# Transformer blocks: softcap, plain, differential and scan attention, with feed-forward layers

A Trainium2 kernel in raw Bass, and a series of changes to it. Each change is traced through the code, then its result is given.

The kernel runs its layers as phases over the activations `m.x` in SBUF; each phase has its own semaphores and closes with an all-engine barrier. In `attention`, `pipelined` gives every engine that calls it 24 steps per trip over 4 trips, two groups of four heads each, and an operation with lag L handles step u in slot u + L. On the plain path `row_piece` computes score pieces, the vector engine collects their negated row maxima in `nm`, `turn_maxima` transposes them, and three bfloat16 parts go by DMA into extra rows of `q_st`, where they shift every score of a query. The scalar engine exponentiates the scores from banks 0 to 3, `weigh` sums them against V in bank 4, `spread_z` broadcasts the denominators, `normalise` divides, and `project` with `add` puts the result into `m.x`. Hand-counted semaphores, together with each engine's program order, order the reads and writes of the PSUM banks.

## The inputs

The reference program's inputs, by name, type and shape:

~~~text
L0_attn_a_X: float32 [2, 1024, 256]
L0_attn_a_Wq: float32 [256, 512]
L0_attn_a_Wk: float32 [256, 256]
L0_attn_a_Wv: float32 [256, 256]
L0_attn_a_Wo: float32 [512, 256]
L0_attn_b_Wq: float32 [256, 256]
L0_attn_b_Wk: float32 [256, 64]
L0_attn_b_Wv: float32 [256, 64]
L0_attn_b_Wproj: float32 [256, 256]
L0_ffn_W1: float32 [512, 256]
L0_ffn_b1: float32 [512]
L0_ffn_W2: float32 [512, 512]
L0_ffn_b2: float32 [512]
L0_ffn_W3: float32 [256, 512]
L0_ffn_b3: float32 [256]
L1_attn_a_Wq: float32 [256, 512]
L1_attn_a_Wk: float32 [256, 128]
L1_attn_a_Wv: float32 [256, 64]
L1_attn_a_Wo: float32 [256, 256]
L1_attn_a_lq1: float32 [16, 16]
L1_attn_a_lq2: float32 [16, 16]
L1_attn_a_lk1: float32 [16, 16]
L1_attn_a_lk2: float32 [16, 16]
L1_attn_a_rms_w: float32 [16]
L1_attn_b_Wq: float32 [256, 256]
L1_attn_b_Wk: float32 [256, 256]
L1_attn_b_Wv: float32 [256, 256]
L1_attn_b_Wo: float32 [256, 256]
L1_attn_b_Wbeta: float32 [256, 16]
L1_attn_b_ln_w: float32 [16, 16]
L1_attn_b_ln_b: float32 [16, 16]
L1_attn_b_Wg1: float32 [256, 16]
L1_attn_b_Wg2: float32 [16, 256]
L1_attn_b_norm_w: float32 [256]
L1_ffn_gate_W_packed: int32 [2048, 128]
L1_ffn_gate_scales: float32 [2048, 8]
L1_ffn_up_W_packed: int32 [2048, 128]
L1_ffn_up_scales: float32 [2048, 8]
L1_ffn_down_W_packed: int32 [256, 1024]
L1_ffn_down_scales: float32 [256, 64]
~~~

## The kernel

This version passes the check below. Parts that the changes do not touch are left out, as marked.

~~~python
from contextlib import ExitStack
import concourse.bass as bass
import numpy as np
from concourse import mybir
F32 = mybir.dt.float32
BF16 = mybir.dt.bfloat16
I32 = mybir.dt.int32
ALU = mybir.AluOpType
ACT = mybir.ActivationFunctionType
AX = mybir.AxisListType
ds = bass.ds
P = 128
B, T, C = 2, 1024, 256
TOK = B * T
TILES = TOK // P
BT = T // P
KC = C // P
QB = 512
NEG = -1.0e30
class Phase:
    def __init__(self, nc, tag):
        self.nc, self.tag, self.sems, self.stack = nc, tag, [], ExitStack()
    def sem(self, name):
        s = self.nc.alloc_semaphore(name=f"{self.tag}_{name}")
        self.sems.append(s)
        return s
    def sb(self, name, shape, dt=F32):
        return self.stack.enter_context(self.nc.sbuf_tensor(f"{self.tag}_{name}", shape, dt))
    def close(self):
        self.nc.clear_and_free_semaphores(self.sems)
        self.nc.all_engine_barrier()
        self.stack.close()
def load_and_constants(nc, m, x_d):
    ph = Phase(nc, "init")
    x_loaded, filled, made = ph.sem("x_loaded"), ph.sem("filled"), ph.sem("made")
    with nc.Block() as block:
        @block.sync
        def _(sp):
            sp.dma_start(m.x[:], x_d.rearrange("b (t p) c -> p (b t) c", p=P)).then_inc(x_loaded, 16)
            sp.wait_ge(x_loaded, 16)
        @block.gpsimd
        def _(pool):
            pool.memset(m.ident[:], 0.0).then_inc(filled, 1)
            pool.memset(m.later_k[:], 0.0).then_inc(filled, 1)
            pool.memset(m.later_q[:], 0.0).then_inc(filled, 1)
            pool.memset(m.keep[:], 1.0).then_inc(filled, 1)
# ... lines 47 to 56 left out
        def _(dve):
            dve.wait_ge(made, 1)
            dve.tensor_copy(m.ident_b[:], m.ident[:]).then_inc(made, 1)
    ph.close()
def norm_transpose(nc, m, tag, interleave=False):
# ... lines 62 to 68 left out
    with nc.Block() as block:
        @block.vector
        def _(dve):
# ... lines 72 to 78 left out
            dve.wait_ge(root, 1)
            dve.reciprocal(rstd[:], rstd[:]).then_inc(inverse, 1)
            dve.wait_ge(inverse, 1)
            for t in range(TILES):
                dve.tensor_scalar(xn[:, t, :], m.x[:, t, :], mv[:, t, 0:1], rstd[:, t:t + 1],
# ... lines 84 to 88 left out
        def _(act):
            act.wait_ge(var_eps, TILES + 1)
            act.activation(rstd[:], rstd[:], ACT.Sqrt).then_inc(root, 1)
            for q in range(TILES // 4):
                act.wait_ge(turned, 2 * q + 1)
                act.copy(m.xnT[:, 0, q * 512:(q + 1) * 512], m.ps[:, 2 * q, :])
        @block.tensor
        def _(pe):
            for q in range(TILES // 4):
                pe.wait_ge(normed, 4 * q + 4)
                for c in range(KC):
                    for t in range(4):
                        src = xn[:, 4 * q + t, c::2] if interleave else xn[:, 4 * q + t, c * P:(c + 1) * P]
                        last = pe.transpose(m.ps[:, 2 * q + c, t * P:(t + 1) * P], src, m.ident[:])
                    last.then_inc(turned, 1)
# ... lines 104 to 179 left out
        @block.scalar
        def _(act):
            for n in range(len(items)):
                a = n % 2
                act.wait_ge(summed, n + 1)
                act.copy(parts[:, a, 0, :], r[:, a, :]).then_inc(high, 1)
                act.wait_ge(low1, n + 1)
                act.copy(parts[:, a, 1, :], rest[:, a, :]).then_inc(mid, 1)
            if vpad > hd:
                act.wait_ge(padded, 1)
            for t in range(TILES):
                act.wait_ge(v_product, t + 1)
                act.copy(v_sb[:, t, :, 0:hd],
                         m.ps[:, 4 + t % 4, 0:kv * hd].rearrange("p (h d) -> p h d", h=kv)).then_inc(v_copied, 1)
    ph.close()
Q_PARTS = (0, 0, 0, 1, 1, 2)
K_PARTS = (0, 1, 2, 0, 1, 0)
HG = 4
GB = 16 // HG
def pipelined(e, ops, per, iters, lead=8):
    def slot(i, s, end):
        for lag, fn in ops:
            if 0 <= s - lag < end:
                fn(i, s - lag)
    assert max(lag for lag, _ in ops) < lead <= per
    for s in range(lead):
        slot(0, s, per)
    with e.Fori(0, iters - 1) as i:
        for s in range(lead, per + lead):
            slot(i, s, per + lead)
    for s in range(lead, per + max(lag for lag, _ in ops)):
        slot(iters - 1, s, per)
def wait(e, sem, i, each, k):
    if isinstance(i, int):
        if i * each + k > 0:
            e.wait_ge(sem, i * each + k)
    else:
        assert k > 0
        e.wait_ge(sem, i * each + k)
def attention(nc, m, tag, scr, v_sb, wo_d, hd, kv_in_group, q_rows, scale, softcap):
    ph = Phase(nc, tag)
    plain = not softcap
    stacks = 1 if 6 * hd <= 96 else 2
    per = 6 // stacks
    rows = per * hd
    aug = 3 if plain else 0
    ER = 3
    wo = ph.sb("wo", [P, GB, C])
    q_st = ph.sb("q_st", [rows + aug, 2, HG, stacks, T], BF16)
    k_st = ph.sb("k_st", [rows + aug, 2, kv_in_group, stacks, T], BF16)
    v_st = ph.sb("v_st", [P, 2, BT, kv_in_group, 32])
    e = ph.sb("e", [P, ER, HG, QB])
    rz = ph.sb("rz", [P, QB])
    y = ph.sb("y", [P, QB])
    if plain:
        q_row = ph.sb("q_row", [rows, 2, HG, T], BF16)
        k_row = ph.sb("k_row", [rows, 2, T], BF16)
        y_raw = ph.sb("y_raw", [P, QB])
        nm = ph.sb("nm", [P, HG, BT])
        nm_two = ph.sb("nm_two", [P, HG, 2, 4])
        nmT = ph.sb("nmT", [HG * BT, P])
        nmp = ph.sb("nmp", [HG * BT, 3, P], BF16)
        spread = ph.sb("spread", [P, P])
    else:
        ones = ph.sb("ones", [P, 32])
# ... lines 245 to 248 left out
    exped, masked, weighed = ph.sem("exped"), ph.sem("masked"), ph.sem("weighed")
    raw_copied, z_spread = ph.sem("raw_copied"), ph.sem("z_spread")
    inverse, y_scaled, o_ready, o_added = ph.sem("inverse"), ph.sem("y_scaled"), ph.sem("o_ready"), ph.sem("o_added")
    row_scores, row_max, max_turned = ph.sem("row_scores"), ph.sem("row_max"), ph.sem("max_turned")
    max_step, max_staged = ph.sem("max_step"), ph.sem("max_staged")
    steps = [(qb, kt) for qb in range(T // QB) for kt in range((qb + 1) * QB // P)]
    NS, NQ = len(steps), T // QB
    PER, ITERS = 2 * NS, B * GB // 2
    ends = {s: qb for s, (qb, kt) in enumerate(steps) if kt == (qb + 1) * QB // P - 1}
    share = HG // kv_in_group
    N_DMA, SPLIT = 13, 6
    PIECES = 12
    lo_of = lambda qb, kt: max(kt * P - qb * QB, 0)
    def place(u):
        g, s = u // NS, u % NS
        return g, g % 2, s, *steps[s], lo_of(*steps[s])
    def piece(n):
        h, r = n // PIECES, n % PIECES
        if r < 4:
            return h, r, 0, (r + 1) * P, None
        t, c = 4 + (r - 4) // 2, (r - 4) % 2
        return h, t, c * QB, QB if c == 0 else (t - 3) * P, c
    with nc.Block() as block:
        @block.sync
        def _(sp):
            sp.dma_start(wo[:], wo_d.rearrange("(j p) n -> p j n", p=P)).then_inc(wo_loaded, 16)
            def stage(g):
                b, j, par = g // GB, g % GB, g % 2
                tok = slice(b * T, (b + 1) * T)
                for n in range(6):
                    row, st = (n % per) * hd, n // per
                    sp.dma_start(q_st[row:row + hd, par, :, st, :],
                                 scr[Q_PARTS[n], j * HG * hd:(j + 1) * HG * hd, tok]
                                 .rearrange("(h d) t -> d h t", d=hd)).then_inc(staged[par], 16)
                    k0 = q_rows + j * kv_in_group * hd
                    sp.dma_start(k_st[row:row + hd, par, :, st, :],
                                 scr[K_PARTS[n], k0:k0 + kv_in_group * hd, tok]
                                 .rearrange("(h d) t -> d h t", d=hd)).then_inc(staged[par], 16)
                sp.dma_start(v_st[:, par, :, :, :], v_sb[:, b * BT:(b + 1) * BT,
                                                         j * kv_in_group:(j + 1) * kv_in_group, :]).then_inc(staged[par], 16)
            def stage_rows(g):
                b, j, par = g // GB, g % GB, g % 2
                tok = slice(b * T, (b + 1) * T)
                for n in range(6):
                    sp.dma_start(q_row[n * hd:(n + 1) * hd, par, :, :],
                                 scr[Q_PARTS[n], j * HG * hd:(j + 1) * HG * hd, tok]
                                 .rearrange("(h d) t -> d h t", d=hd)).then_inc(row_staged[par], 16)
                    k0 = q_rows + j * hd
                    sp.dma_start(k_row[n * hd:(n + 1) * hd, par, :],
                                 scr[K_PARTS[n], k0:k0 + hd, tok]).then_inc(row_staged[par], 16)
            if plain:
                stage_rows(0)
                stage_rows(1)
            for g in range(B * GB):
                if g >= 2:
                    sp.wait_ge(weighed, (g - 1) * NS)
                stage(g)
                if plain:
                    sp.wait_ge(max_step, SPLIT * (g + 1))
                    for s in range(3):
                        sp.dma_start(q_st[rows + s:rows + s + 1, g % 2, :, 0, :], nmp[:, s, :]).then_inc(max_staged, 16)
                    if g + 2 < B * GB:
                        stage_rows(g + 2)
        @block.tensor
        def _(pe):
            pe.wait_ge(ones_set, 3 if plain else 1)
            pe.wait_ge(wo_loaded, 16)
            def row_piece(k):
                def run(i, u):
                    g, par, s, *_ = place(u)
                    n = 4 * s + k
                    h, t, key, keys, c = piece(n)
                    if n == 0:
                        pe.wait_ge(row_staged[par], i * (12 * 16) + (g // 2 + 1) * 12 * 16)
                    wait(pe, row_max, i, 4 * PER, 4 * u + k - 1)
                    last = pe.matmul(m.ps[:, 5 + k % 2, 0:keys], q_row[:, par, h, t * P:(t + 1) * P],
                                     k_row[:, par, key:key + keys], start=True, stop=True)
                    if c != 0:
                        last = pe.matmul(m.ps[:, 5 + k % 2, keys - P:keys], m.ident_b[:], m.later_k[:],
                                         start=False, stop=True, skip_group_check=True)
                    last.then_inc(row_scores, 1)
                return run
            def turn_maxima(i, u):
                g, par, s, *_ = place(u)
                if s == NS - 1:
                    wait(pe, max_step, i, 2 * SPLIT, g * SPLIT + 1)
                    wait(pe, o_added, i, 4 * NQ, 2 * (g - 1) * NQ + 2)
                    pe.transpose(m.ps[0:HG * BT, 7, 0:P], nm[:].rearrange("p h t -> p (h t)"), m.ident[:]).then_inc(max_turned, 1)
            def scores(p):
                def run(i, u):
                    g, par, s, qb, kt, lo = place(u)
                    if s == 0 and p == 0:
                        pe.wait_ge(staged[par], i * (16 * N_DMA) + (g // 2 + 1) * 16 * N_DMA)
                        if plain:
                            pe.wait_ge(max_staged, i * 96 + (g + 1) * 48)
                    wait(pe, s_read[p], i, PER, u)
                    for h in (2 * p, 2 * p + 1):
                        for st in range(stacks):
                            last = pe.matmul(m.ps[:, h, lo:QB], k_st[:, par, h // share, st, kt * P:(kt + 1) * P],
                                             q_st[:, par, h, st, qb * QB + lo:(qb + 1) * QB],
                                             start=(st == 0), stop=(st == stacks - 1))
                        if plain and kt * P >= qb * QB:
                            last = pe.matmul(m.ps[:, h, lo:lo + P], m.ident_b[:], m.later_q[:],
                                             start=False, stop=True, skip_group_check=True)
                    last.then_inc(s_ready[p], 1)
                return run
            def weigh(i, u):
                g, par, s, qb, kt, lo = place(u)
                wait(pe, exped, i, PER, u + 1)
                if kt * P >= qb * QB and not plain:
                    wait(pe, masked, i, 2 * BT, g * BT + kt + 1)
                if kt == 0:
                    wait(pe, raw_copied if plain else y_scaled, i, 2 * NQ, g * NQ + qb)
                for h in range(HG):
                    last = pe.matmul(m.ps[32 * h:32 * h + 32, 4, lo:QB], v_st[:, par, kt, h // share, :],
                                     e[:, u % ER, h, lo:QB], start=(kt == 0), stop=(s in ends))
                if not plain:
                    for h in range(HG):
                        last = pe.matmul(m.ps[32 * h:32 * h + 32, 5, lo:QB], ones[:], e[:, u % ER, h, lo:QB],
                                         start=(kt == 0), stop=(s in ends))
                last.then_inc(weighed, 1)
            def spread_z(i, u):
                g, par, s, qb, *_ = place(u)
                if s in ends:
                    wait(pe, raw_copied, i, 2 * NQ, g * NQ + qb + 1)
                    wait(pe, o_added, i, 4 * NQ, 2 * (g * NQ + qb))
                    if qb == 0 or g == 0 or not isinstance(i, int):
                        wait(pe, max_step, i, 2 * SPLIT, (g + qb) * SPLIT + 2)
                    pe.matmul(m.ps[:, 7, :], spread[:], y_raw[:], start=True, stop=True).then_inc(z_spread, 1)
            def project(half):
                def run(i, u):
                    g, par, s, qb, *_ = place(u)
                    if s not in ends:
                        return
                    bank = 7 if plain else 6 + half
                    wait(pe, y_scaled, i, 2 * NQ, g * NQ + qb + 1)
                    wait(pe, o_added, i, 4 * NQ, 2 * (g * NQ + qb) + half - (0 if plain else 1))
                    j = (i % 2) * 2 + g if isinstance(i, int) else (i + g // 2) % 2 * 2 + par
                    w = wo[:, j % GB, :] if isinstance(i, int) else wo[:, ds(j, 1), :].rearrange("p o c -> p (o c)")
                    for t in range(2):
                        q = (2 * half + t) * P
                        last = pe.matmul(m.ps[:, bank, t * C:(t + 1) * C], y[:, q:q + P], w, start=True, stop=True)
                    last.then_inc(o_ready, 1)
                return run
            if plain:
                pipelined(pe, [(1, turn_maxima), (0, row_piece(0)), (15, scores(0)), (0, row_piece(1)), (15, scores(1)), (0, row_piece(2)),
                               (17, weigh), (0, row_piece(3)), (18, spread_z),
                               (19, project(0)), (20, project(1))], PER, ITERS, lead=23)
            else:
                pipelined(pe, [(0, scores(0)), (0, scores(1)), (2, weigh), (3, project(0)), (4, project(1))], PER, ITERS)
        @block.scalar
        def _(act):
            def from_scores(i, u):
                g, par, s, qb, kt, lo = place(u)
                wait(act, weighed, i, PER, u - ER + 1)
                for p in range(2):
                    wait(act, s_ready[p], i, PER, u + 1)
                    src, dst = m.ps[:, 2 * p:2 * p + 2, lo:QB], e[:, u % ER, 2 * p:2 * p + 2, lo:QB]
                    if softcap:
                        act.activation(dst, src, ACT.Tanh, scale=scale / softcap).then_inc(s_read[p], 1)
                    else:
                        act.activation(dst, src, ACT.Exp, scale=scale).then_inc(s_read[p], 1)
            def exponential(i, u):
                g, par, s, qb, kt, lo = place(u)
                wait(act, s_read[1], i, PER, u + 1)
                tile = e[:, u % ER, :, lo:QB]
                act.activation(tile, tile, ACT.Exp, scale=softcap).then_inc(exped, 1)
            def signal(i, u):
                wait(act, s_read[1], i, PER, u + 1)
                act.sem_inc(exped, 1)
            def copy_raw(i, u):
                g, par, s, qb, *_ = place(u)
                if s in ends:
                    wait(act, weighed, i, PER, u + 1)
                    wait(act, y_scaled, i, 2 * NQ, g * NQ + qb)
                    act.copy(y_raw[:], m.ps[:, 4, :]).then_inc(raw_copied, 1)
            if plain:
                pipelined(act, [(15, from_scores), (15, signal), (17, copy_raw)], PER, ITERS, lead=23)
            else:
                pipelined(act, [(0, from_scores), (1, exponential)], PER, ITERS)
        @block.gpsimd
        def _(pool):
            if plain:
                pool.memset(k_st[rows:rows + aug, :, :, :, :], 1.0).then_inc(ones_set, 1)
                pool.wait_ge(ones_set, 1)
                pool.memset(spread[:], 0.0).then_inc(ones_set, 1)
                pool.wait_ge(ones_set, 2)
                sel = spread[:].rearrange("p (h r) -> p h r", r=32)
                pool.affine_select(out=sel, in_=sel, compare_op=ALU.not_equal, fill=1.0, base=-16,
                                   pattern=[[-32, HG], [0, 32]], channel_multiplier=1).then_inc(ones_set, 1)
            else:
                pool.memset(ones[:], 1.0).then_inc(ones_set, 1)
                def mask(i, u):
                    g, par, s, qb, kt, lo = place(u)
                    if kt * P >= qb * QB:
                        wait(pool, exped, i, PER, u + 1)
                        tile = e[:, u % ER, :, lo:lo + P]
                        pool.tensor_tensor(tile, tile, m.keep[:, None, :].to_broadcast([P, HG, P]),
                                           ALU.mult).then_inc(masked, 1)
                pipelined(pool, [(1, mask)], PER, ITERS)
        @block.vector
        def _(dve):
            def maxima(i, u):
                g, par, s, *_ = place(u)
                for k in range(4):
                    h, t, key, keys, c = piece(4 * s + k)
                    if 4 * s + k == 0:
                        wait(dve, max_turned, i, 2, g)
                    wait(dve, row_scores, i, 4 * PER, 4 * u + k + 1)
                    dst = nm[:, h, t:t + 1] if c is None else nm_two[:, h, c, t - 4:t - 3]
                    dve.tensor_reduce(dst, m.ps[:, 5 + k % 2, 0:keys], AX.X, ALU.max, negate=True).then_inc(row_max, 1)
            def split_maxima(i, u):
                g, par, s, *_ = place(u)
                if s != NS - 1:
                    return
                step = lambda k: wait(dve, max_step, i, 2 * SPLIT, g * SPLIT + k)
                wait(dve, row_max, i, 4 * PER, 4 * u + 4)
                dve.tensor_tensor(nm[:, :, 4:8], nm_two[:, :, 0, :], nm_two[:, :, 1, :], ALU.min).then_inc(max_step, 1)
                wait(dve, max_staged, i, 96, g * 48)
                wait(dve, max_turned, i, 2, g + 1)
                dve.tensor_copy(nmT[:], m.ps[0:HG * BT, 7, 0:P]).then_inc(max_step, 1)
                step(2)
                dve.tensor_copy(nmp[:, 0, :], nmT[:]).then_inc(max_step, 1)
                step(3)
                dve.tensor_tensor(nmT[:], nmT[:], nmp[:, 0, :], ALU.subtract).then_inc(max_step, 1)
                step(4)
                dve.tensor_copy(nmp[:, 1, :], nmT[:]).then_inc(max_step, 1)
                step(5)
                dve.tensor_tensor(nmp[:, 2, :], nmT[:], nmp[:, 1, :], ALU.subtract).then_inc(max_step, 1)
            def normalise(i, u):
                g, par, s, qb, *_ = place(u)
                if s not in ends:
                    return
                n = g * NQ + qb
                if plain:
                    wait(dve, z_spread, i, 2 * NQ, n + 1)
                else:
                    wait(dve, weighed, i, PER, u + 1)
                dve.reciprocal(rz[:], m.ps[:, 7 if plain else 5, :]).then_inc(inverse, 1)
                wait(dve, inverse, i, 2 * NQ, n + 1)
                wait(dve, o_ready, i, 4 * NQ, 2 * n)
                dve.tensor_tensor(y[:], y_raw[:] if plain else m.ps[:, 4, :], rz[:], ALU.mult).then_inc(y_scaled, 1)
            def add(half):
                def run(i, u):
                    g, par, s, qb, *_ = place(u)
                    if s not in ends:
                        return
                    wait(dve, o_ready, i, 4 * NQ, 2 * (g * NQ + qb) + half + 1)
                    b = (i * 2 + g) // GB if isinstance(i, int) else (i + g // 2) // 2
                    rows_x = m.x[:, ds(b * BT + (qb * 4 + 2 * half), 2), :]
                    dve.tensor_tensor(rows_x, rows_x, m.ps[:, 7 if plain else 6 + half, :]
                                      .rearrange("p (t c) -> p t c", c=C), ALU.add).then_inc(o_added, 1)
                return run
            if plain:
                pipelined(dve, [(0, maxima), (18, normalise), (19, add(0)), (20, add(1)), (0, split_maxima)],
                          PER, ITERS, lead=23)
            else:
                pipelined(dve, [(2, normalise), (3, add(0)), (4, add(1))], PER, ITERS)
    ph.close()
def in_blocks(e, n, body):
    body(0)
    with e.Fori(1, n) as i:
        body(i)
def wait_from(e, sem, i, each, k=0):
    assert k >= 0
    if not isinstance(i, int) or i * each + k > 0:
        e.wait_ge(sem, i * each + k)
def relu_ffn(nc, m, tag, w1_d, b1_d, w2_d, b2_d, w3_d, b3_d):
    ph = Phase(nc, tag)
    H = 512
    HT = H // P
    w1 = ph.sb("w1", [P, KC, H])
    w2 = ph.sb("w2", [P, HT, H])
    w3 = ph.sb("w3", [P, HT, C])
    b1 = ph.sb("b1", [P, HT])
    b2 = ph.sb("b2", [P, HT])
    b3 = ph.sb("b3", [P, C])
    h1 = ph.sb("h1", [P, HT, QB])
    h2 = ph.sb("h2", [P, HT, QB])
# ... lines 528 to 530 left out
    NB = TOK // QB
    with nc.Block() as block:
        @block.sync
        def _(sp):
            sp.dma_start(w1[:], w1_d.rearrange("(k p) n -> p k n", p=P)).then_inc(loaded, 16)
            sp.dma_start(w2[:], w2_d.rearrange("(k p) n -> p k n", p=P)).then_inc(loaded, 16)
            sp.dma_start(w3[:], w3_d.rearrange("(k p) n -> p k n", p=P)).then_inc(loaded, 16)
            sp.dma_start(b1[:], b1_d).then_inc(loaded, 16)
            sp.dma_start(b2[:], b2_d).then_inc(loaded, 16)
            sp.dma_start(b3[:], b3_d.partition_broadcast(P)).then_inc(loaded, 16)
        @block.gpsimd
        def _(pool):
            pool.wait_ge(loaded, 96)
            for t in range(TILES):
                pool.tensor_tensor(m.x[:, t, :], m.x[:, t, :], b3[:], ALU.add).then_inc(b3_added, 1)
# ... lines 546 to 586 left out
        def _(dve):
            dve.wait_ge(b3_added, TILES)
            def block_of(i):
                for t in range(HT):
                    wait_from(dve, p3, i, HT, t + 1)
                    row = m.x[:, ds(i * HT + t, 1), :]
                    dve.tensor_tensor(row, row, m.ps[:, 4 + t:5 + t, 0:C], ALU.add).then_inc(added, 1)
            in_blocks(dve, NB, block_of)
    ph.close()
MLP = 2048
def dequantise(nc, m, a):
# ... lines 598 to 605 left out
    with nc.Block() as block:
# ... lines 607 to 618 left out
        def _(dve):
            dve.wait_ge(loaded, 16 * 27)
            n = 0
            for w in range(3):
                for odd in range(2):
# ... lines 624 to 630 left out
                    dve.wait_ge(step, n + 2)
                    dve.scalar_tensor_tensor(val[:], code[:], 4.0, code[:], ALU.max, ALU.add).then_inc(step, 1)
                    dve.tensor_scalar(half[:], sign[:], -0.125, 0.5, ALU.mult, ALU.add).then_inc(step, 1)
                    dve.wait_ge(step, n + 4)
                    dve.scalar_tensor_tensor(val[:], code[:], 6.0, val[:], ALU.max, ALU.add).then_inc(step, 1)
                    dve.wait_ge(step, n + 5)
                    dve.scalar_tensor_tensor(val[:], code[:], 6.0, val[:], ALU.max, ALU.add).then_inc(step, 1)
                    dve.wait_ge(step, n + 6)
                    dve.scalar_tensor_tensor(val[:], val[:], -16.0, half[:], ALU.add, ALU.mult).then_inc(step, 1)
                    dve.wait_ge(step, n + 7)
                    dve.tensor_tensor(dst, val[:], scale[:, w, :], ALU.mult).then_inc(step, 1)
                    n += 8
    ph.close()
def gated_ffn(nc, m, tag):
    ph = Phase(nc, tag)
    NT, NB = MLP // P, TOK // QB
# ... lines 647 to 650 left out
    with nc.Block() as block:
        @block.tensor
        def _(pe):
            def first(i, n):
                cols = slice(n * P, (n + 1) * P)
                wait_from(pe, gated, i, NT, max(n - 1, 0))
                for w, bank, done in ((m.wg, 0, gate), (m.wu, 2, up)):
                    for k in range(2):
# ... lines 659 to 670 left out
            def block_of(i):
                first(i, 0)
                for n in range(NT):
                    if n + 1 < NT:
                        first(i, n + 1)
                    second(i, n)
            in_blocks(pe, NB, block_of)
        @block.scalar
        def _(act):
            def block_of(i):
                for n in range(NT):
                    wait_from(act, gate, i, NT, n + 1)
                    if n >= 2:
                        wait_from(act, gated, i, NT, n - 1)
                    act.activation(ge[:, n % 2, :], m.ps[:, n % 2, :], ACT.Gelu_apprx_tanh).then_inc(gelued, 1)
            in_blocks(act, NB, block_of)
# ... lines 687 to 701 left out
def diff_attention(nc, m, a, tag, scr, v_sb):
    ph = Phase(nc, tag)
    HD, U = 16, HG * BT
    PER, ITERS = 2 * U, GB
# ... lines 706 to 728 left out
    def place(u):
        b, h, t = (u // U) % 2, (u // BT) % HG, u % BT
        return b, h, t, (t + 1) * P
    with nc.Block() as block:
        @block.sync
        def _(sp):
            for n, name in enumerate(("lq1", "lk1", "lq2", "lk2")):
                sp.dma_start(lv[:, n, :], a[name].partition_broadcast(P)).then_inc(lam_loaded, 16)
            for g in range(2 * GB):
# ... lines 738 to 741 left out
                for n in range(6):
# ... lines 743 to 745 left out
                    sp.dma_start(k_st[n * HD:(n + 1) * HD, b, :, :],
                                 scr[K_PARTS[n], 512 + j * 32:512 + (j + 1) * 32, tok]
                                 .rearrange("(h d) t -> d h t", d=HD)).then_inc(staged[b], 16)
                sp.dma_start(v_st[:, b, :, :], v_sb[:, b * BT:(b + 1) * BT, j, :]).then_inc(staged[b], 16)
        @block.tensor
        def _(pe):
# ... lines 752 to 799 left out
            def softmax(i, u):
                b, h, t, L = place(u)
                wait(act, lowered, i, PER, u + 1)
                wait(act, turned, i, PER, u - 1)
                act.activation(pr[:, u % 2, 0:L], t2[:, u % 2, 0:L], ACT.Exp, bias=low[:, u % 4:u % 4 + 1], scale=-1.0,
                               accum_out=z2[:, u % 4:u % 4 + 1]).then_inc(p_done, 1)
            def copy(i, u):
                b, h, t, L = place(u)
                wait(act, turned, i, PER, u + 1)
                wait(act, valued, i, PER, u - 1)
                bank = 4 + (t % 2 if t < 4 else 0)
                src = m.ps[:, bank, 0:L] if t < 4 else m.ps[:, bank:bank + 2, :].rearrange("p a n -> p (a n)")[:, 0:L]
                act.copy(prT[:, u % 2, 0:L], src).then_inc(copied, 1)
            pipelined(act, [(0, exps), (1, softmax), (2, copy)], PER, ITERS)
        @block.gpsimd
        def _(pool):
            def mask(i, u):
                b, h, t, L = place(u)
                wait(pool, exped, i, 2 * PER, 2 * u + 2)
                tile = e[:, u % 4, 0, t * P:L]
                pool.tensor_tensor(tile, tile, m.later_k[:], ALU.add).then_inc(masked, 1)
            pipelined(pool, [(0, mask)], PER, ITERS)
        @block.vector
        def _(dve):
# ... lines 824 to 835 left out
            dve.wait_ge(lam_step, 5)
            def maxima(i, u):
                b, h, t, L = place(u)
                wait(dve, scored, i, PER, u + 1)
                if t < 4:
                    src = m.ps[:, 2 * (t % 2):2 * (t % 2) + 2, 0:L]
                else:
                    src = m.ps[:, 0:4, :].rearrange("p (s a) n -> p s (a n)", s=2)[:, :, 0:L]
                dve.tensor_reduce(nm[:, u % 4, :], src, AX.X, ALU.max, negate=True).then_inc(maxed, 1)
            def mix(i, u):
                b, h, t, L = place(u)
# ... lines 847 to 849 left out
                wait(dve, exped, i, 2 * PER, 2 * u + 2)
                dve.reciprocal(rz[:, k, :], z[:, k, :]).then_inc(inv, 1)
                wait(dve, inv, i, PER, u + 2)
                dve.scalar_tensor_tensor(c[:, k:k + 1], rz[:, k, 1:2], nlam[:, ds(hh, 1)], z[:, k, 0:1],
                                         ALU.mult, ALU.mult).then_inc(coef, 1)
                dve.tensor_scalar(rz[:, k, 0:1], rz[:, k, 0:1], -1.0, None, ALU.mult).then_inc(coef, 1)
                wait(dve, coef, i, 2 * PER, 2 * u + 1)
                dve.tensor_scalar(e[:, er, 1, 0:L], e[:, er, 1, 0:L], c[:, k:k + 1], None, ALU.mult).then_inc(mixed, 1)
# ... lines 858 to 864 left out
            def result(i, u):
                b, h, t, L = place(u)
                k = u % 4
                wait(dve, p_done, i, PER, u + 1)
                dve.reciprocal(rz2[:, k:k + 1], z2[:, k:k + 1]).then_inc(inv2, 1)
                wait(dve, inv2, i, PER, u + 1)
                wait(dve, valued, i, PER, u + 1)
# ... lines 872 to 876 left out
def norm_project(nc, m, tag, w_d, g_d, eps, factor):
# ... lines 878 to 885 left out
    with nc.Block() as block:
        @block.sync
        def _(sp):
            sp.dma_start(w[:], w_d.rearrange("(k p) n -> p k n", p=P)).then_inc(loaded, 16)
            sp.dma_start(g[:], g_d.partition_broadcast(P)).then_inc(loaded, 16)
        @block.vector
        def _(dve):
            y = m.y_tok
            dve.tensor_tensor(sq[:], y[:], y[:], ALU.mult).then_inc(step, 1)
            dve.wait_ge(step, 1)
            dve.tensor_reduce(ms[:], sq[:].rearrange("p t (h d) -> p t h d", d=16), AX.X, ALU.add).then_inc(step, 1)
            dve.wait_ge(step, 2)
            dve.tensor_scalar(ms[:], ms[:], 1.0 / 16, eps, ALU.mult, ALU.add).then_inc(step, 1)
            dve.wait_ge(root, 1)
            dve.reciprocal(ms[:], ms[:]).then_inc(step, 1)
            dve.wait_ge(step, 4)
            dve.wait_ge(loaded, 32)
# ... lines 903 to 925 left out
            def turn(t):
                pe.wait_ge(step, 6 + 2 * t)
                if t >= 2:
                    pe.wait_ge(copied, t - 1)
                for k in range(KC):
                    last = pe.transpose(m.ps[:, t % 2, k * P:(k + 1) * P], sq[:, t, k * P:(k + 1) * P], m.ident[:])
                last.then_inc(turned, 1)
# ... lines 933 to 944 left out
CH = 16
NCH = T // CH
NG = 4
HL = 8
def ttt_project(nc, m, a, tag):
# ... lines 950 to 965 left out
    with nc.Block() as block:
# ... lines 967 to 980 left out
        def _(pe):
# ... lines 982 to 988 left out
            for t in range(TILES):
# ... lines 990 to 993 left out
                for bank, col, n in ((0, 0, C), (1, C, 2 * C), (2, 3 * C, 16)):
                    for c in range(KC):
                        pe.matmul(m.ps[:, s + bank, 0:n], m.xnT[:, c, t * P:(t + 1) * P], w[:, c, col:col + n],
                                  start=(c == 0), stop=(c == KC - 1))
                pe.matmul(m.ps[:, s, C:2 * C], g1T[:, t * P:(t + 1) * P], wg2[:], start=True, stop=True).then_inc(product, 1)
            pe.wait_ge(acts, 1)
            pe.wait_ge(keyed, 1)
# ... lines 1001 to 1015 left out
        def _(act):
# ... lines 1017 to 1030 left out
            for n in range(16):
                act.wait_ge(turned, n + 1)
                c, q = (n // 4) % 2, n % 4
                dst = (qT if n < 8 else kT)[:, c, q * QB:(q + 1) * QB]
                act.copy(dst, m.ps[:, n % 8, :]).then_inc(copied, 1)
        @block.vector
        def _(dve):
            for t in range(TILES):
# ... lines 1039 to 1045 left out
                dve.wait_ge(target, t + 1)
                dve.tensor_reduce(kn[:, t, :], sq[:].rearrange("p (h d) -> p h d", d=CH), AX.X, ALU.add).then_inc(norm, 1)
            dve.wait_ge(norm, TILES)
            dve.tensor_scalar(kn[:], kn[:], 1e-6, None, ALU.add).then_inc(norm, 1)
            dve.wait_ge(root, 1)
            dve.reciprocal(kn[:], kn[:]).then_inc(norm, 1)
            dve.wait_ge(norm, TILES + 2)
            kf = k_flat[:].rearrange("p t (h d) -> p t h d", d=CH)
# ... lines 1054 to 1066 left out
def ttt_scan(nc, m, a, tag):
# ... lines 1068 to 1074 left out
    S = ph.sb("S", [P, NG, CH])
# ... lines 1076 to 1091 left out
    LINKS, PER = 15, 8
    bc = lambda x: x[:, :, None].to_broadcast([P, NG, CH])
    with nc.Block() as block:
# ... lines 1095 to 1117 left out
        def _(pool):
# ... lines 1119 to 1129 left out
            pool.wait_ge(made, 5)
            def spread(i, n):
                wait(pool, qh_ready, i, PER, n - 1)
                for src, dst in ((kT, kT_bd), (qT, qT_bd)):
# ... lines 1134 to 1141 left out
            def early(i, n):
                wait(pe, bd_p, i, 4 * PER, 4 * n + 4)
                wait(pe, at_done, i, PER, n - 1)
                for g in range(NG):
                    last = pe.matmul(m.ps[:, 4 + n % 2, g * P:(g + 1) * P], kT_bd[:, n % 2, g, :],
                                     qT_bd[:, n % 2, g, :], start=True, stop=True)
                last.then_inc(at_ready, 1)
# ... lines 1149 to 1173 left out
            def square_root(i, n):
                wait(act, var_ready, i, PER, n + 1)
                act.activation(root[:], var[:], ACT.Sqrt).then_inc(rooted, 1)
            def copy(i, n):
                wait(act, qh_ready, i, PER, n + 1)
                act.copy(qh[:, ds(i * PER + n, 1), :, :], m.ps[:, 2 + n % 2, 0:NG * CH]
                         .rearrange("p (o g e) -> p o g e", o=1, e=CH)).then_inc(qh_copied, 1)
            pipelined(act, [(0, square_root), (1, copy)], PER, NCH // PER, lead=4)
        @block.vector
        def _(dve):
# ... lines 1184 to 1189 left out
            FIRST = 2
            def done(i, n, k):
                wait(dve, chain, i, PER * LINKS, n * LINKS + k + FIRST)
            def variance(i, n):
                kh = m.ps[:, 0, 0:NG * CH].rearrange("p (g e) -> p g e", e=CH)
                wait(dve, kh_ready, i, PER, n + 1)
                dve.tensor_reduce(mu[:], kh, AX.X, ALU.add).then_inc(chain, 1)
                done(i, n, 1)
                dve.scalar_tensor_tensor(cen[:], bc(mu), -1.0 / CH, kh, ALU.mult, ALU.add).then_inc(chain, 1)
                done(i, n, 2)
                dve.tensor_tensor(sq[:], cen[:], cen[:], ALU.mult).then_inc(chain, 1)
                done(i, n, 3)
                dve.tensor_reduce(var[:], sq[:], AX.X, ALU.add).then_inc(chain, 1)
                done(i, n, 4)
                dve.tensor_scalar(var[:], var[:], 1.0 / CH, 1e-6, ALU.mult, ALU.add).then_inc(var_ready, 1)
            def spread_k(i, n):
                wait(dve, ds_ready, i, PER, n - 1)
                keys = kc[:, ds(i * PER + n, 1), :, 0:CH].rearrange("p o g d -> p (o g) d")[:, :, None, :]
                dve.tensor_tensor(k_bd[:, n % 2, :, :].rearrange("p g (h d) -> p g h d", d=CH),
                                  keys.to_broadcast([P, NG, HL, CH]),
                                  block_mask[:].rearrange("p (h d) -> p h d", d=CH)[:, None, :, :]
                                  .to_broadcast([P, NG, HL, CH]), ALU.mult).then_inc(k_spread, 1)
            def gradient(i, n):
                wait(dve, rooted, i, PER, n + 1)
                dve.reciprocal(rstd[:], root[:]).then_inc(chain, 1)
                done(i, n, 5)
                dve.tensor_tensor(hat[:], cen[:], bc(rstd), ALU.mult).then_inc(chain, 1)
# ... lines 1217 to 1226 left out
                dve.tensor_tensor(pg[:], gw[:], hat[:], ALU.mult).then_inc(chain, 1)
                dve.tensor_reduce(m1[:], gw[:], AX.X, ALU.add).then_inc(chain, 1)
                done(i, n, 10)
                dve.tensor_reduce(m2[:], pg[:], AX.X, ALU.add).then_inc(chain, 1)
                done(i, n, 12)
                dve.tensor_tensor(hm[:], hat[:], bc(m2), ALU.mult).then_inc(chain, 1)
# ... lines 1233 to 1239 left out
            def mask(i, n):
                wait(dve, at_ready, i, PER, n + 1)
                wait(dve, qh_ready, i, PER, n - 1)
                dve.tensor_tensor(at[:, n % 2, :, :], m.ps[:, 4 + n % 2, :].rearrange("p (g c) -> p g c", c=P),
                                  tri[:, None, :].to_broadcast([P, NG, P]), ALU.mult).then_inc(at_done, 1)
            def advance(i, n):
                wait(dve, ds_ready, i, PER, n + 1)
                dve.tensor_tensor(S[:], S[:], m.ps[:, 1, 0:NG * CH].rearrange("p (g e) -> p g e", e=CH),
                                  ALU.add).then_inc(s_ready, 1)
# ... lines 1249 to 1263 left out
        def _(sp):
            sp.dma_start(z[:], a["scr_q"].rearrange("(t p) n -> p t n", p=P)).then_inc(loaded, 16)
            sp.dma_start(lw[:, 0, :], a["ln_w"].partition_broadcast(P)).then_inc(loaded, 16)
            sp.dma_start(lw[:, 1, :], a["ln_b"].partition_broadcast(P)).then_inc(loaded, 16)
        @block.scalar
        def _(act):
            act.wait_ge(step, 6)
            act.activation(var[:], var[:], ACT.Sqrt).then_inc(root, 1)
# ... lines 1272 to 1274 left out
            def then(ins):
                n[0] += 1
                ins.then_inc(step, 1)
                dve.wait_ge(step, n[0])
# ... lines 1279 to 1298 left out
        def _(sp):
            sp.dma_start(out_d.rearrange("b (t p) c -> p (b t) c", p=P), m.x[:]).then_inc(stored, 16)
            sp.wait_ge(stored, 16)
# ... lines 1302 to 1304 left out
def build_program(nc, a, out_d, limit=99):
    m = Memory()
    with ExitStack() as ctx:
        def sb(name, shape, dt=F32):
            return ctx.enter_context(nc.sbuf_tensor(name, shape, dt))
# ... lines 1310 to 1319 left out
        m.ps = ctx.enter_context(nc.psum_tensor("ps", [P, 8, 512], F32))
# ... lines 1321 to 1325 left out
def STAGES(nc, m, a):
    def attn_softcap():
        norm_transpose(nc, m, "n1")
        with nc.sbuf_tensor("v_a", [P, TILES, 8, 32], F32) as v_sb:
            project_rope(nc, m, "pa", a["wqk_a"], 6, a["wv_a"], 8, 32, 32, a["cos_a"], a["sin_a"], a["scr_a"], v_sb)
            attention(nc, m, "aa", a["scr_a"], v_sb, a["wo_a"], 32, 2, 512, 256.0 ** -0.5, 50.0)
    def ffn(tag):
        norm_transpose(nc, m, tag + "n")
        relu_ffn(nc, m, tag, a["w1"], a["b1"], a["w2"], a["b2"], a["w3"], a["b3"])
    def attn_plain():
        norm_transpose(nc, m, "n3")
        with nc.sbuf_tensor("v_b", [P, TILES, 4, 32], F32) as v_sb:
            project_rope(nc, m, "pb", a["wqk_b"], 3, a["wv_b"], 4, 16, 32, a["cos_b"], a["sin_b"], a["scr_b"], v_sb)
            attention(nc, m, "ab", a["scr_b"], v_sb, a["wo_b"], 16, 1, 256, 0.25, None)
    def gated(tag):
        norm_transpose(nc, m, tag + "n", interleave=True)
        gated_ffn(nc, m, tag)
    def attn_diff():
        norm_transpose(nc, m, "n5")
        with nc.sbuf_tensor("y_tok", [P, TILES, C], F32) as m.y_tok:
            with nc.sbuf_tensor("v_d", [P, TILES, 4, 16], F32) as v_sb:
                project_rope(nc, m, "pd", a["wqk_d"], 5, a["wv_d"], 4, 16, 16, a["cos_d"], a["sin_d"], a["scr_d"], v_sb)
                diff_attention(nc, m, a, "ad", a["scr_d"], v_sb)
            norm_project(nc, m, "od", a["wo_d"], a["rms_d"], 1e-8, 1.0 - (0.8 - 0.6 * float(np.exp(-0.3 * 0))))
    def attn_ttt():
        norm_transpose(nc, m, "n7")
        with ExitStack() as st:
            sb = lambda name, shape: st.enter_context(nc.sbuf_tensor(name, shape, F32))
            m.q_tok, m.gate = sb("q_tok", [P, TILES, C]), sb("gate_t", [P, TILES, C])
            with nc.sbuf_tensor("kT_t", [P, KC, TOK], F32) as m.kT:
# ... lines 1356 to 1362 left out
def rope_tables(hd, interleaved, factor=1.0):
# ... lines 1364 to 1371 left out
    return (np.ascontiguousarray(np.tile(cos, (P // hd, 1)), np.float32),
            np.ascontiguousarray(np.tile(sin, (P // hd, 1)), np.float32))
def swap_halves(w, hd):
    n = w.shape[1]
    return w.reshape(-1, n // hd, 2, hd // 2)[:, :, ::-1].reshape(-1, n)
def lay_out(i):
# ... lines 1378 to 1400 left out
    d["rms_d"] = np.tile(f["L1_attn_a_rms_w"], 16)
# ... lines 1402 to 1406 left out
    def hidden(p):
        return np.ascontiguousarray(p.T.reshape(-1, MLP // 256, P, 2).transpose(0, 1, 3, 2).reshape(-1, MLP))
# ... lines 1409 to 1413 left out
SCRATCH = {"scr_a": (3, 768, TOK), "scr_b": (3, 384, TOK), "scr_d": (3, 640, TOK)}
SCRATCH_F32 = {"scr_k": (TOK, 16 * 17), "scr_t": (TOK, C), "scr_q": (TOK, C)}
def kernel(**inputs):
# ... lines 1417 to 1420 left out
    a = {k[3:]: nc.dram_tensor(k, v.shape, mybir.dt.from_np(v.dtype), kind="ExternalInput").ap()
         for k, v in arrays.items()}
    for k, shape in SCRATCH.items():
        a[k] = nc.dram_tensor(k, shape, BF16, kind="Internal").ap()
    for k, shape in SCRATCH_F32.items():
        a[k] = nc.dram_tensor(k, shape, F32, kind="Internal").ap()
    out = nc.dram_tensor("out", (B, T, C), F32, kind="ExternalOutput").ap()
# ... lines 1428 to 1430 left out
~~~

## The check

Each version is built for the chip and then run in the instruction-level simulator with its race detector on. The run must end, and the outputs must be finite and agree with the reference within bounds. A version can fail by a data race (a PSUM bank conflict among them), a semaphore race, a deadlock, NaN or inf, wrong values, a read of memory that it has not written, or a refusal by the build. The simulator fills memory that was never written with NaN and refuses most reads of bytes that still belong to an earlier tile.

## Change 1, to the kernel above

~~~diff
--- before.py
+++ after.py
@@ -201,7 +201,6 @@
         for lag, fn in ops:
             if 0 <= s - lag < end:
                 fn(i, s - lag)
-    assert max(lag for lag, _ in ops) < lead <= per
     for s in range(lead):
         slot(0, s, per)
     with e.Fori(0, iters - 1) as i:
@@ -320,11 +319,11 @@
                     h, t, key, keys, c = piece(n)
                     if n == 0:
                         pe.wait_ge(row_staged[par], i * (12 * 16) + (g // 2 + 1) * 12 * 16)
-                    wait(pe, row_max, i, 4 * PER, 4 * u + k - 1)
-                    last = pe.matmul(m.ps[:, 5 + k % 2, 0:keys], q_row[:, par, h, t * P:(t + 1) * P],
+                    wait(pe, row_max, i, 4 * PER, 4 * u + k)
+                    last = pe.matmul(m.ps[:, 6, 0:keys], q_row[:, par, h, t * P:(t + 1) * P],
                                      k_row[:, par, key:key + keys], start=True, stop=True)
                     if c != 0:
-                        last = pe.matmul(m.ps[:, 5 + k % 2, keys - P:keys], m.ident_b[:], m.later_k[:],
+                        last = pe.matmul(m.ps[:, 6, keys - P:keys], m.ident_b[:], m.later_k[:],
                                          start=False, stop=True, skip_group_check=True)
                     last.then_inc(row_scores, 1)
                 return run
~~~

The change removes the assertion in `pipelined`, makes `row_piece` write every score piece to bank 6 of `m.ps`, and makes its `row_max` wait one count higher. Two things are to be checked: whether each `tensor_reduce` in `maxima` reads the bank that `row_piece` filled for that piece, and whether the vector engine can always reach the `row_max` count that `row_piece` now awaits.

`row_piece` fills bank 6 for every `k`, while `maxima` still reduces `m.ps[:, 5 + k % 2, 0:keys]`. Pieces with `k` 0 or 2 thus reduce bank 5, which nothing on the plain path writes and only the vector engine reads, so nothing collides there. Earlier phases did write it: `norm_transpose` fills its 512 columns with normalised rows at `2 * q + c` = 5. The maxima are wrong but finite. They enter `q_st` rows 96 to 98 against ones in `k_st`, one number for all keys of a query. The sums in `y_raw` and the row-16 denominators that `spread_z` broadcasts carry the same factor, so it cancels in `y`; at `scale` 0.25 float32 has room for a shift of about 348, and the pass rests on the leftovers and the scores, all computed from normalised rows, staying inside it.

Piece n = 4u + k waits for n reductions. Reduction n - 1 needs `row_scores` n, already signalled. Vector work queued before it takes `z_spread`, `o_ready` and `max_turned` from matmuls issued before piece n, since lags 18, 19 and 20 match on both engines and `turn_maxima` opens its slot. The count is always reached, and each reduction of bank 6 ends before the next write.

Verdict: it passes the check.

Result: the version passed the check.

## Change 2, to the kernel above

~~~diff
--- before.py
+++ after.py
@@ -371,10 +371,10 @@
                 g, par, s, qb, *_ = place(u)
                 if s in ends:
                     wait(pe, raw_copied, i, 2 * NQ, g * NQ + qb + 1)
-                    wait(pe, o_added, i, 4 * NQ, 2 * (g * NQ + qb))
+                    wait(pe, y_scaled, i, 2 * NQ, g * NQ + qb)
                     if qb == 0 or g == 0 or not isinstance(i, int):
                         wait(pe, max_step, i, 2 * SPLIT, (g + qb) * SPLIT + 2)
-                    pe.matmul(m.ps[:, 7, :], spread[:], y_raw[:], start=True, stop=True).then_inc(z_spread, 1)
+                    pe.matmul(m.ps[:, 5, :], spread[:], y_raw[:], start=True, stop=True).then_inc(z_spread, 1)
             def project(half):
                 def run(i, u):
                     g, par, s, qb, *_ = place(u)
~~~

The change moves the matmul of `spread_z` from bank 7 to bank 5 of `m.ps` and replaces its `o_added` wait with one on `y_scaled`. Two things are to be checked: whether the scores that `row_piece` puts in bank 5 and the `spread_z` product stay apart in time, and whether the reciprocal in `normalise` reads the bank that `spread_z` writes.

In slot 21 the PE queue holds `row_piece(2)` for u = 21, then `weigh`, `row_piece(3)`, and `spread_z` for u = 3, the end of block 0. Piece 4 * 21 + 2 = 86 has `k` = 2 and goes to bank 5, the bank `spread_z` now writes. `row_piece(3)` waits for `row_max` 4 * 21 + 3 - 1 = 86, which covers pieces 0 to 85 only. `spread_z` waits for `raw_copied` 1, for `max_step` 2, reached by group 0's split in vector slot 11, and for `y_scaled` 0, which emits no wait.

None of these counts contains the reduction of piece 86. The vector engine starts that `tensor_reduce` on `row_scores` 87 and reads 384 columns of bank 5 while `spread_z` may be writing the bank. The Trainium skill's page on PSUM says the hardware raises an error for such a pair instead of arbitrating.

The reciprocal still reads bank 7 in the plain path, so `rz` would also miss the sums. That is a second fault, met later: `normalise` follows `maxima` in the vector slot.

Verdict: it fails with a data race.

Result: the version failed with a data race.

~~~text
PsumBankConflict: PSUM bank conflict (core 0): DVE READ(ps) and the earlier PE WRITE(ps) both use PSUM bank 5, partitions 0-31, and nothing orders them: the earlier instruction is PE instruction #2278 and engine DVE is only synchronized with PE instructions through #2271. Two engines may not access one 2048-byte PSUM bank within the same 32-partition quadrant at the same time, reads included and whether or not their bytes overlap (here partitions 0-127 on PE and 0-127 on DVE): the bank is one single-ported RAM per partition and the hardware does not arbitrate. On trn2 the NEFF runs to completion and NRT reports TRAINIUM_NC_ERROR_TYPE_PSUM_COLLISION (NRT_EXEC_COMPLETED_WITH_ERR, code 1004), a colliding read can return corrupted data and a colliding Activation or DVE write is mostly dropped; measured for every pairing of a PE write, an Activation read or write and a DVE read or write in one block, clean across quadrants and across banks. Order the two with a semaphore wait, or put them on different banks. (neuron-cc's scheduler fences such pairs, in a pass concourse does not run; Tile serializes the accesses to each PSUM bank.)
[cut]
~~~

## Change 3, to the kernel above

~~~diff
--- before.py
+++ after.py
@@ -456,7 +456,7 @@
                         wait(dve, max_turned, i, 2, g)
                     wait(dve, row_scores, i, 4 * PER, 4 * u + k + 1)
                     dst = nm[:, h, t:t + 1] if c is None else nm_two[:, h, c, t - 4:t - 3]
-                    dve.tensor_reduce(dst, m.ps[:, 5 + k % 2, 0:keys], AX.X, ALU.max, negate=True).then_inc(row_max, 1)
+                    dve.tensor_reduce(dst, m.ps[:, 6, 0:keys], AX.X, ALU.max, negate=True).then_inc(row_max, 1)
             def split_maxima(i, u):
                 g, par, s, *_ = place(u)
                 if s != NS - 1:
~~~

The change makes every `tensor_reduce` in `maxima` read bank 6 of `m.ps` instead of alternating between banks 5 and 6. Two things are to be checked: whether the bank reduced for each `k` is the one `row_piece` wrote for that `k`, and whether the `row_max` wait in `row_piece` keeps its matmuls out of bank 6 while a reduction reads it.

`row_piece` writes `m.ps[:, 5 + k % 2, 0:keys]`, so pieces with `k` 0 and 2 lie in bank 5, while the reduction now reads bank 6 for every `k`. Even pieces get a maximum of other data. By itself that alters only a shift common to all keys of a query, which the division by the denominator removes.

The waits were counted for two alternating banks. Piece n + 1 waits for `row_max` n, so reductions 0 to n - 1 are over and reduction n may still run. At n = 0 the vector engine waits for `row_scores` 1 and reads columns 0 to 127 of bank 6. Meanwhile `row_piece(1)` has the count 4 * 0 + 1 - 1 = 0, for which `wait` emits nothing.

Piece 1 has `keys` 256 and `c` None, so it issues a score matmul and then the `m.later_k` matmul on columns 128 to 255, both in bank 6. No semaphore orders either against the first `tensor_reduce`. PE write and vector read use the same bank and quadrants at once, at the very first piece.

Verdict: it fails with a data race.

Result: the version failed with a data race.

~~~text
PsumBankConflict: PSUM bank conflict (core 0): DVE READ(ps) and the earlier PE WRITE(ps) both use PSUM bank 6, partitions 0-31, and nothing orders them: the earlier instruction is PE instruction #2068 and engine DVE is only synchronized with PE instructions through #2066. Two engines may not access one 2048-byte PSUM bank within the same 32-partition quadrant at the same time, reads included and whether or not their bytes overlap (here partitions 0-127 on PE and 0-127 on DVE): the bank is one single-ported RAM per partition and the hardware does not arbitrate. On trn2 the NEFF runs to completion and NRT reports TRAINIUM_NC_ERROR_TYPE_PSUM_COLLISION (NRT_EXEC_COMPLETED_WITH_ERR, code 1004), a colliding read can return corrupted data and a colliding Activation or DVE write is mostly dropped; measured for every pairing of a PE write, an Activation read or write and a DVE read or write in one block, clean across quadrants and across banks. Order the two with a semaphore wait, or put them on different banks. (neuron-cc's scheduler fences such pairs, in a pass concourse does not run; Tile serializes the accesses to each PSUM bank.)
[cut]
~~~

## Change 4, on top of change 1

~~~diff
--- before.py
+++ after.py
@@ -201,6 +201,7 @@
         for lag, fn in ops:
             if 0 <= s - lag < end:
                 fn(i, s - lag)
+    assert max(lag for lag, _ in ops) < lead <= per
     for s in range(lead):
         slot(0, s, per)
     with e.Fori(0, iters - 1) as i:
@@ -331,8 +332,8 @@
                 g, par, s, *_ = place(u)
                 if s == NS - 1:
                     wait(pe, max_step, i, 2 * SPLIT, g * SPLIT + 1)
-                    wait(pe, o_added, i, 4 * NQ, 2 * (g - 1) * NQ + 2)
-                    pe.transpose(m.ps[0:HG * BT, 7, 0:P], nm[:].rearrange("p h t -> p (h t)"), m.ident[:]).then_inc(max_turned, 1)
+                    wait(pe, y_scaled, i, 2 * NQ, (g - 1) * NQ + 1)
+                    pe.transpose(m.ps[0:HG * BT, 5, 0:P], nm[:].rearrange("p h t -> p (h t)"), m.ident[:]).then_inc(max_turned, 1)
             def scores(p):
                 def run(i, u):
                     g, par, s, qb, kt, lo = place(u)
@@ -370,10 +371,10 @@
                 g, par, s, qb, *_ = place(u)
                 if s in ends:
                     wait(pe, raw_copied, i, 2 * NQ, g * NQ + qb + 1)
-                    wait(pe, o_added, i, 4 * NQ, 2 * (g * NQ + qb))
+                    wait(pe, y_scaled, i, 2 * NQ, g * NQ + qb)
                     if qb == 0 or g == 0 or not isinstance(i, int):
                         wait(pe, max_step, i, 2 * SPLIT, (g + qb) * SPLIT + 2)
-                    pe.matmul(m.ps[:, 7, :], spread[:], y_raw[:], start=True, stop=True).then_inc(z_spread, 1)
+                    pe.matmul(m.ps[:, 5, :], spread[:], y_raw[:], start=True, stop=True).then_inc(z_spread, 1)
             def project(half):
                 def run(i, u):
                     g, par, s, qb, *_ = place(u)
@@ -455,7 +456,7 @@
                         wait(dve, max_turned, i, 2, g)
                     wait(dve, row_scores, i, 4 * PER, 4 * u + k + 1)
                     dst = nm[:, h, t:t + 1] if c is None else nm_two[:, h, c, t - 4:t - 3]
-                    dve.tensor_reduce(dst, m.ps[:, 5 + k % 2, 0:keys], AX.X, ALU.max, negate=True).then_inc(row_max, 1)
+                    dve.tensor_reduce(dst, m.ps[:, 6, 0:keys], AX.X, ALU.max, negate=True).then_inc(row_max, 1)
             def split_maxima(i, u):
                 g, par, s, *_ = place(u)
                 if s != NS - 1:
@@ -465,7 +466,7 @@
                 dve.tensor_tensor(nm[:, :, 4:8], nm_two[:, :, 0, :], nm_two[:, :, 1, :], ALU.min).then_inc(max_step, 1)
                 wait(dve, max_staged, i, 96, g * 48)
                 wait(dve, max_turned, i, 2, g + 1)
-                dve.tensor_copy(nmT[:], m.ps[0:HG * BT, 7, 0:P]).then_inc(max_step, 1)
+                dve.tensor_copy(nmT[:], m.ps[0:HG * BT, 5, 0:P]).then_inc(max_step, 1)
                 step(2)
                 dve.tensor_copy(nmp[:, 0, :], nmT[:]).then_inc(max_step, 1)
                 step(3)
@@ -483,7 +484,7 @@
                     wait(dve, z_spread, i, 2 * NQ, n + 1)
                 else:
                     wait(dve, weighed, i, PER, u + 1)
-                dve.reciprocal(rz[:], m.ps[:, 7 if plain else 5, :]).then_inc(inverse, 1)
+                dve.reciprocal(rz[:], m.ps[:, 5, :]).then_inc(inverse, 1)
                 wait(dve, inverse, i, 2 * NQ, n + 1)
                 wait(dve, o_ready, i, 4 * NQ, 2 * n)
                 dve.tensor_tensor(y[:], y_raw[:] if plain else m.ps[:, 4, :], rz[:], ALU.mult).then_inc(y_scaled, 1)
@@ -499,7 +500,7 @@
                                       .rearrange("p (t c) -> p t c", c=C), ALU.add).then_inc(o_added, 1)
                 return run
             if plain:
-                pipelined(dve, [(0, maxima), (18, normalise), (19, add(0)), (20, add(1)), (0, split_maxima)],
+                pipelined(dve, [(0, maxima), (0, split_maxima), (18, normalise), (19, add(0)), (20, add(1))],
                           PER, ITERS, lead=23)
             else:
                 pipelined(dve, [(2, normalise), (3, add(0)), (4, add(1))], PER, ITERS)
~~~

The change restores the assertion, reads row scores from bank 6, moves the maxima transpose and `spread_z` with their readers to bank 5 under `y_scaled` waits, and puts `split_maxima` before `normalise`. Two things are to be checked: whether each write to bank 5 follows the last read of its earlier contents, and whether `split_maxima` awaits nothing that depends on vector work now queued behind it.

Bank 5 now has two writers: the transpose for group g in slot 12g + 12, and `spread_z` for blocks n = 2g and 2g + 1 in slots 12g + 21 and 12g + 29. The transpose awaits `y_scaled` 2g - 1, so block 2g - 2, the last one spread before it, has passed its reciprocal: the multiply that signals `y_scaled` waits for `inverse`. `spread_z` awaits `y_scaled` n for the reciprocal before it, and `max_step` 6g + 2 or 6(g + 1) + 2 for the copy into `nmT`; the last block of all skips the `max_step` wait, since no transpose comes between it and the block before. Row scores keep to bank 6, where piece n waits for n reductions. Bank 7 is left to `project` and `add`.

`split_maxima` for group g stands in vector slot 12g + 11, where only `add(1)` of block 2g - 2 now follows it. The transpose it awaits needs `max_step` 6g + 1, which `split_maxima` itself signals, and `y_scaled` 2g - 1 from slot 12g + 9. The `project(1)` ahead of that transpose needs `o_added` 4g - 3, given by `add(0)` in slot 12g + 10. Nothing that `split_maxima` awaits needs `add(1)`, and 20 < 23 <= 24 satisfies the assertion.

Verdict: it passes the check.

Result: the version passed the check.

## Change 5, on top of change 4

~~~diff
--- before.py
+++ after.py
@@ -484,7 +484,7 @@
                     wait(dve, z_spread, i, 2 * NQ, n + 1)
                 else:
                     wait(dve, weighed, i, PER, u + 1)
-                dve.reciprocal(rz[:], m.ps[:, 5, :]).then_inc(inverse, 1)
+                dve.reciprocal(rz[:], m.ps[:, 7 if plain else 5, :]).then_inc(inverse, 1)
                 wait(dve, inverse, i, 2 * NQ, n + 1)
                 wait(dve, o_ready, i, 4 * NQ, 2 * n)
                 dve.tensor_tensor(y[:], y_raw[:] if plain else m.ps[:, 4, :], rz[:], ALU.mult).then_inc(y_scaled, 1)
~~~

The change makes the reciprocal in `normalise` read bank 7 of `m.ps` in the plain path and leaves it on bank 5 in the softcap path. Two things are to be checked: whether the bank read into `rz` is the one that `spread_z` fills before `z_spread`, and whether the matmuls of `project` into bank 7 are ordered against that read.

In the version it starts from, `spread_z` writes `m.ps[:, 5, :]` and signals `z_spread`. `normalise` waits for that count and now reads `m.ps[:, 7, :]`. The plain path's only writer of bank 7 is `project`, whose `bank = 7 if plain else 6 + half`. The reciprocal for block n thus takes the projected rows that `project(1)` left for block n - 1, and for block 0 whatever an earlier phase left. The denominators in bank 5 are never read.

The accesses are ordered. `project(1)` of block n - 1 stands before `spread_z` of block n in the PE queue: slot 12g + 19 against 12g + 21, and 12g + 23 against 12g + 29. The Trainium skill's TensorE page says matmuls complete in program order, so `z_spread` covers it. `project(0)` of block n waits for `y_scaled` n + 1, signalled after the reciprocal. No collision arises.

What remains is the value. `y` is `y_raw` times the reciprocal of an unrelated projection, so the attention rows are not normalised, and `add` puts wrong numbers into `m.x`.

Verdict: it gives wrong values.

Result: the version gave wrong values.

~~~text
output 0 (2, 1024, 256): relative error 2.440e+00 (under 2e-2 is asked for); farthest at (0, 884, 81): 6209.17333984375 for 12.084388732910156
~~~

## Change 6, on top of change 4

~~~diff
--- before.py
+++ after.py
@@ -466,7 +466,7 @@
                 dve.tensor_tensor(nm[:, :, 4:8], nm_two[:, :, 0, :], nm_two[:, :, 1, :], ALU.min).then_inc(max_step, 1)
                 wait(dve, max_staged, i, 96, g * 48)
                 wait(dve, max_turned, i, 2, g + 1)
-                dve.tensor_copy(nmT[:], m.ps[0:HG * BT, 5, 0:P]).then_inc(max_step, 1)
+                dve.tensor_copy(nmT[:], m.ps[0:HG * BT, 7, 0:P]).then_inc(max_step, 1)
                 step(2)
                 dve.tensor_copy(nmp[:, 0, :], nmT[:]).then_inc(max_step, 1)
                 step(3)
~~~

The change makes the copy into `nmT` in `split_maxima` read bank 7 of `m.ps` instead of bank 5. Two things are to be checked: whether the matmuls of `project` into bank 7 are ordered against that copy, and whether the bank it reads holds the transposed maxima that `turn_maxima` announces through `max_turned`.

The copy for group g stands in vector slot 12g + 11 and waits for `max_turned` g + 1, signalled by the transpose in PE slot 12g + 12. The last `project` before it, `project(1)` of block 2g - 2 in slot 12g + 11, is earlier in the PE queue, and the Trainium skill's TensorE page has matmuls complete in program order. The next `project` needs a `y_scaled` that needs a `z_spread`, and that `spread_z` waits for `max_step` 6g + 2, the copy itself. Bank 7 is not written during the read.

`turn_maxima` writes bank 5, so `nmT` misses the maxima. It gets rows 0 to 31 and columns 0 to 127 of bank 7: finite projected rows, or an earlier phase's values for group 0. These reach `q_st` rows 96 to 98 against ones in `k_st`, one number per head and query, equal for all keys.

The exponentials of a query gain one factor, which `weigh` puts into both the V sums and the row-16 denominator. `rz`, read from bank 5 where `spread_z` writes, cancels it. At `scale` 0.25 float32 has room for a shift of about 348, and masked scores stay at -1e30; the pass rests on the scores and these numbers, all computed from normalised rows, staying inside that room.

Verdict: it passes the check.

Result: the version passed the check.
